# A change to a kernel

A Trainium2 kernel in Tile for eight cores. Each change is traced through the code before it is run; then its result is given, and at the end why.

## The inputs

From the reference program:

~~~python
kernel_name = 'mk_decoder_preln_d1_seqx_r8_b1c0e4'
~~~

The reference program's inputs, by name, type and shape, before any split over the cores:

~~~text
x: bfloat16 [16, 128, 256]
ctx_2048: bfloat16 [16, 128, 256]
L0_attn_W_qkv: bfloat16 [256, 768]
L0_attn_b_qkv: bfloat16 [768]
L0_attn_W_out: bfloat16 [256, 256]
L0_attn_b_out: bfloat16 [256]
L0_xattn_Wh: bfloat16 [2, 128, 128]
L0_xattn_wg_w: bfloat16 [256, 256]
L0_xattn_wo_w: bfloat16 [256, 256]
L0_xattn_gn_gamma: bfloat16 [256]
L0_xattn_gn_beta: bfloat16 [256]
L0_ffn_W_up: bfloat16 [256, 256]
L0_ffn_W_down: bfloat16 [256, 256]
L0_ffn_W_gate: bfloat16 [8, 256]
L0_ffn_W_expert: bfloat16 [256, 256]
~~~

## The kernel

This version passes the check below. Parts that the changes do not touch are left out, as marked.

~~~python
import numpy as np
import ml_dtypes
from concourse import bass, mybir
from concourse.libnrt import PhysicalAddress, logical_to_physical_core_id
from concourse.kernels.custom_comms.operand import get_peer_info
BF = mybir.dt.bfloat16
F32 = mybir.dt.float32
ALU = mybir.AluOpType
ACTF = mybir.ActivationFunctionType
AX = mybir.AxisListType
N_CORES = 8
NEG = -1e30
# ... lines 13 to 15 left out
def _constants():
    p = np.arange(128)
    k = np.arange(64)
    ident = np.eye(128)
    mask = np.where(k[None, :] <= (p % 64)[:, None], 0.0, NEG)
    par = np.stack([(p // 16) % 2 == 0, (p // 16) % 2 == 1], axis=1).astype(np.float64)
    blob = np.concatenate([ident, -ident, mask, par], axis=1).astype(ml_dtypes.bfloat16)
    gam = 1.0 - 2.0 ** (-5.0 - np.arange(2, dtype=np.float64))
    idx = np.arange(128, dtype=np.float64)
    expo = idx[None, :] - idx[:, None]
    D = np.where(expo[None] <= 0, gam[:, None, None] ** expo[None], 0.0)
    Dn = D / np.sqrt(D.sum(axis=-1))[:, None, :] / np.sqrt(128.0)
    dn_t = Dn.transpose(2, 0, 1)
    per = [dn_t[:, :, 64 * w : 64 * w + 64].reshape(128, 128) for w in range(2)]
    dn = np.concatenate([per[r % 2] for r in range(N_CORES)], axis=0).astype(np.float32)
    return blob, np.ascontiguousarray(dn)
def _pa(arm, logical):
    at = PhysicalAddress.from_phys(logical_to_physical_core_id(logical))
    return PhysicalAddress(arm.pa.node_id, at.rid, at.pnc)
def _bc(ap, n):
    return ap.unsqueeze(2).to_broadcast([ap.shape[0], ap.shape[1], n])
def _bm(ap, n):
    return ap.unsqueeze(1).to_broadcast([ap.shape[0], n, ap.shape[1]])
def kernel(tc, ins, outs):
    nc = tc.nc
    out = outs[0]
    blob, dn = _constants()
    c_blob = nc.inline_tensor(blob, name="c_blob")
    c_dn = nc.inline_tensor(dn, name="c_dn")
    V, A, P, T, S = nc.vector, nc.scalar, nc.gpsimd, nc.tensor, nc.sync
    ET = mybir.EngineType
    with tc.sbuf_pool(name="sb", bufs=1) as sb, tc.psum_pool(name="psr", bufs=8) as psr:
        def bank(name, cols=512, dt=F32):
            return psr.tile([128, cols], dt, name=name, tag="r")
        def tbank(name):
            return bank(name, 1024, BF)
        def sbt(name, shape, dt=BF):
            return sb.tile(shape, dt, name=name)
        def mm(o, l, r, start=False):
            T.matmul(o, lhsT=l, rhs=r, start=start, stop=True, skip_group_check=True)
        def w_tile(key):
            return sbt(key, [128, 2, 256])
        def w_load(eng, w, key):
            eng.dma_start(out=w[:, :, 0:256], in_=ins[key].rearrange("(k p) n -> p k n", p=128))
        x = sbt("x", [128, 2, 256])
        cst = sbt("cst", [128, 322])
        ident, negid, mask = cst[:, 0:128], cst[:, 128:256], cst[:, 256:320]
        wqkv = sbt("wqkv", [128, 2, 768])
        brow = sbt("brow", [1, 256])
        ctx = sbt("ctx", [128, 4, 256])
        wh = sbt("wh", [128, 2, 128])
        wout, wo, wg = w_tile("L0_attn_W_out"), w_tile("L0_xattn_wo_w"), w_tile("L0_xattn_wg_w")
        wup, wdn = w_tile("L0_ffn_W_up"), w_tile("L0_ffn_W_down")
        wex = sbt("wex", [128, 2, 256])
        wgt = sbt("wgt", [128, 2, 8])
        wgate = sbt("wgate", [8, 256])
        rows = sbt("rows", [6, 128])
        rows2 = sbt("rows2", [4, 128])
        bcol = sbt("bcol", [128, 6], F32)
        bvb = sbt("bvb", [128, 2])
        vcf = sbt("vcf", [128, 4], F32)
        dnt = sbt("dnt", [128, 128], F32)
        ones = sbt("ones", [128, 512])
        eps = sbt("eps", [128, 2], F32)
        vbd = sbt("vbd", [128, 4, 8, 34])
        parf = sbt("parf", [128, 2], F32)
        ev = sbt("ev", [128, 3, 128])
        fin = sbt("fin", [128, 16, 256])
        bsrc = ins["L0_attn_b_qkv"]
        qkv_src = ins["L0_attn_W_qkv"].rearrange("(k p) n -> p k n", p=128)
        S.dma_start(out=x[:], in_=ins["x"].rearrange("(t b) s f -> (b s) t f", b=2))
        A.dma_start(out=cst[:], in_=c_blob[:, :])
        S.dma_start(out=wqkv[:, :, 0:512], in_=qkv_src[:, :, 0:512])
        P.dma_start(out=rows[:], in_=bsrc.rearrange("(c p) -> c p", p=128))
        S.dma_start(out=wqkv[:, :, 512:768], in_=qkv_src[:, :, 512:768])
        S.dma_start(out=ctx[:], in_=ins["ctx_2048"].rearrange("b p f -> p b f"))
        P.dma_start(out=brow[:], in_=ins["L0_attn_b_out"][:].unsqueeze(0))
        w_load(S, wout, "L0_attn_W_out")
        S.dma_start(out=wh[:], in_=ins["L0_xattn_Wh"].rearrange("h d e -> d h e"))
        w_load(S, wo, "L0_xattn_wo_w")
        S.dma_start(out=rows2[0:2, :], in_=ins["L0_xattn_gn_gamma"].rearrange("(c p) -> c p", p=128))
        S.dma_start(out=rows2[2:4, :], in_=ins["L0_xattn_gn_beta"].rearrange("(c p) -> c p", p=128))
        w_load(S, wup, "L0_ffn_W_up")
        w_load(S, wdn, "L0_ffn_W_down")
        w_load(S, wg, "L0_xattn_wg_w")
        S.dma_start(out=wgate[:], in_=ins["L0_ffn_W_gate"][:, :])
# ... lines 102 to 108 stand in the diff
            V.memset(eps[:, 1:2], 1e-3)
            V.memset(vbd[:], 0.0)
            V.memset(vbd[0:64, :, :, 16:17], 1.0)
            V.memset(vbd[64:128, :, :, 33:34], 1.0)
            def warm(n, dep=None):
                wb = bank("warm")
                for _ in range(n):
                    l = ones[:, 0:128] if dep is None else dep
# ... lines 117 to 123 stand in the diff
            def stats(src):
                st = sb.tile([128, 6], F32, name="st", tag="st", bufs=4)
                V.bn_stats(out=st[:], in_=src)
                mv = sb.tile([128, 2], F32, name="mv", tag="mv", bufs=4)
                V.bn_aggr(out=mv[:], in_=st[:])
                return mv
            def std(mv):
                rs = sb.tile([128, 1], F32, name="rs", tag="rs", bufs=4)
                rsqrt(rs[:], mv[:, 1:2], 0)
                return rs
            def norm(dst, src, mv, rs):
                V.tensor_scalar(out=dst, in0=src, scalar1=mv[:, 0:1], scalar2=rs[:], op0=ALU.subtract, op1=ALU.mult)
            def tr2(src, name):
                ps = tbank(name)
                for k in range(2):
                    T.transpose(ps[:, 128 * k : 128 * k + 128], src[:, 128 * k : 128 * k + 128], ident)
                return ps[:, 0:256].rearrange("p (k n) -> p k n", k=2)
            xn = [sbt(f"xn{t}", [128, 256]) for t in range(2)]
            xnt = sbt("xnt", [128, 2, 256])
            mv0 = stats(x[:, 0, :])
            rs0 = std(mv0)
            mv1 = stats(x[:, 1, :])
            rs1 = std(mv1)
            bps = bank("bps", 1024, BF)
            T.transpose(bps[:, 0:6], rows[:, :], ident[0:6, 0:6])
            V.tensor_copy(out=bcol[:], in_=bps[:, 0:6])
            V.tensor_copy(out=bvb[:], in_=bps[:, 4:6])
            norm(xn[0][:], x[:, 0, :], mv0, rs0)
            norm(xn[1][:], x[:, 1, :], mv1, rs1)
            ss = [bank(f"S{j}") for j in range(4)]
            def mask_seed(j):
                mm(ss[j][:].rearrange("p (g n) -> p g n", g=8), ident, _bm(mask, 8), True)
            mask_seed(0)
            mask_seed(1)
            t0 = tr2(xn[0], "xnt0")
            V.tensor_copy(out=xnt[:, :, 0:128], in_=t0)
            t1 = tr2(xn[1], "xnt1")
            A.copy(out=xnt[:, :, 128:256], in_=t1)
            mask_seed(2)
            mask_seed(3)
            wrf = sbt("wrf", [128, 2], F32)
            wsum = sbt("wsum", [128, 2], F32)
            V.tensor_reduce(out=wrf[:], in_=wh[:], op=ALU.add, axis=AX.X)
            qt = [sbt(f"qt{f}", [128, 256]) for f in range(2)]
            kk = sbt("kk", [128, 2, 2, 256])
            kb = [bank(f"K{f}") for f in range(2)]
            qb = bank("Q")
            for f in range(2):
                for k in range(2):
                    mm(kb[f][:, 0:256], wqkv[:, k, 256 + 128 * f : 384 + 128 * f], xnt[:, k, :], k == 0)
            for f in range(2):
                for k in range(2):
                    mm(qb[:, 256 * f : 256 * f + 256], wqkv[:, k, 128 * f : 128 * f + 128], xnt[:, k, :], k == 0)
            def k_dve(f, e):
                V.tensor_scalar(out=kk[:, e, f, :], in0=kb[f][:, 0:256], scalar1=parf[:, e : e + 1], scalar2=None, op0=ALU.mult)
            A.activation(out=kk[:, 1, 1, :], in_=kb[1][:, 0:256], func=ACTF.Copy, scale=parf[:, 1:2])
            k_dve(0, 0)
            k_dve(0, 1)
            k_dve(1, 0)
            for f in range(2):
                A.activation(out=qt[f][:], in_=qb[:, 256 * f : 256 * f + 256], func=ACTF.Identity, bias=bcol[:, f : f + 1])
            vps = bank("V")
            wv = wqkv[:, :, 512:768].rearrange("p k (c e d) -> p k c e d", e=2, d=16)
            for g in range(4):
                for k in range(2):
                    for e in range(2):
                        mm(
                            vps[64 * e : 64 * e + 64, 128 * g : 128 * g + 128].rearrange("p (c d) -> p c d", c=8),
                            xnt[:, k, 64 * g : 64 * g + 64],
                            wv[:, k, :, e, :],
                            k == 0,
                        )
            for f in range(2):
                for t in range(2):
                    for j in range(4):
                        for bb in range(2):
                            r = slice(32 * j, 32 * j + 32)
                            c = slice(128 * t + 64 * bb, 128 * t + 64 * bb + 64)
                            g = 128 * (2 * t + f)
                            mm(
                                ss[j][64 * bb : 64 * bb + 64, g : g + 128].rearrange("p (e n) -> p e n", e=2),
                                qt[f][r, c],
                                kk[r, :, f, c],
                            )
            for e in range(2):
                r = slice(64 * e, 64 * e + 64)
                A.copy(out=vbd[r, :, :, 17 * e : 17 * e + 16], in_=vps[r].rearrange("p (g c d) -> p g c d", g=4, c=8))
            es, ets, etp, os_ = [], [], [], []
            def etr(j):
                ps = tbank(f"ET{j}")
                for g in range(4):
                    T.transpose(ps[:, 128 * g : 128 * g + 128], es[j][:, 128 * g : 128 * g + 128], ident)
                etp.append(ps)
            def eev(j):
                et = [sb.tile([128, 256], BF, name=f"et{t}", tag="et", bufs=8) for t in range(2)]
                for t in range(2):
                    V.tensor_copy(out=et[t][:], in_=etp[j][:, 256 * t : 256 * t + 256])
                ets.append(et)
            def pv(j, t):
                for f in range(2):
                    for bb in range(2):
                        pr = 4 * f + j
                        mm(
                            os_[t][64 * bb : 64 * bb + 64, 34 * pr : 34 * pr + 34],
                            ets[j][t][:, 128 * f + 64 * bb : 128 * f + 64 * bb + 64],
                            vbd[:, 2 * t + bb, pr, :],
                            True,
                        )
            cps = tbank("cps")
            for i in range(8):
                T.transpose(cps[:, 128 * i : 128 * i + 128], ctx[:, i // 2, 128 * (i % 2) : 128 * (i % 2) + 128], ident)
            xb = [bank(f"xb{t}") for t in range(2)]
            xbv = [xb[t][:, 0:256] for t in range(2)]
            def seed_a(t):
                mm(xbv[t], ident, x[:, t, :], True)
                mm(xbv[t], ones[0:1, 0:128], brow[:])
            def seed_b(t):
                for k in range(2):
                    mm(xbv[t], bvb[:, k : k + 1].to_broadcast([128, 128]), wout[:, k, :])
            def soft_max(j):
                m = sb.tile([128, 8], BF, name="m", tag="m", bufs=4)
                sv = ss[j][:].rearrange("p (g n) -> p g n", g=8)
                V.tensor_reduce(out=m[:], in_=sv, op=ALU.max, axis=AX.X)
                mm(sv, negid, _bc(m[:], 64))
            def soft_exp(j):
                e = sb.tile([128, 512], BF, name="e", tag="e", bufs=4)
                A.activation(out=e[:], in_=ss[j][:], func=ACTF.Exp, scale=0.25)
                es.append(e)
            seed_a(0)
            soft_max(0)
            soft_exp(0)
            seed_b(0)
            soft_max(1)
            soft_exp(1)
            wps = tbank("whT")
            T.transpose(wps[:, 0:4], rows2[:, :], ident[0:4, 0:4])
            for h in range(2):
                T.transpose(wps[:, 128 + 128 * h : 256 + 128 * h], wh[:, h, :], ident)
# ... lines 262 to 275 stand in the diff
            ctxt = sbt("ctxt", [128, 4, 2, 128])
            cpv = cps[:].rearrange("p (b h n) -> p b h n", b=4, h=2)
# ... lines 278 to 286 stand in the diff
            for h in range(2):
# ... lines 288 to 298 stand in the diff
                    mm(fill[:, 0:500], ones[:, 0:128], ones[:, 0:500], True)
            wr = sbt("wr", [128, 2])
            wmean = sbt("wmean", [128, 2, 2], F32)
            wgo = sbt("wgo", [128, 2, 257])
            wbo = sbt("wbo", [128, 2, 256])
            P.tensor_scalar(out=wr[:], in0=wrf[:], scalar1=-1.0 / 256, scalar2=1.0, op0=ALU.mult, op1=ALU.mult)
            for k in range(2):
                P.tensor_scalar(
                    out=wbo[:, k, :], in0=wo[:, k, :], scalar1=vcf[:, 2 + k : 3 + k], scalar2=1.0, op0=ALU.mult, op1=ALU.mult
                )
            at = [sbt(f"at{t}", [128, 256]) for t in range(2)]
            att = [sbt(f"att{t}", [128, 2, 128]) for t in range(2)]
            ovs = [os_[t][:, 0:272].rearrange("p (h d) -> p h d", h=16) for t in range(2)]
            rsum = [sbt(f"rsum{t}", [128, 16], F32) for t in range(2)]
            hps = [bank(f"H{h}") for h in range(2)]
            hh = [sbt(f"hh{h}", [128, 4, 128]) for h in range(2)]
            for h in range(2):
                mm(hps[h][:].rearrange("p (b n) -> p b n", b=4), gm[:, h, :], ctxt[:, :, h, :], True)
            for t in range(2):
                V.reciprocal(out=rsum[t][:], in_=ovs[t][:, :, 16])
            for t in range(2):
                V.tensor_tensor(
                    out=at[t][:].rearrange("p (h d) -> p h d", h=16), in0=ovs[t][:, :, 0:16], in1=_bc(rsum[t][:], 16), op=ALU.mult
                )
            for h in range(2):
                A.copy(out=hh[h][:], in_=hps[h][:].rearrange("p (b n) -> p b n", b=4))
            for t in range(2):
                V.tensor_copy(out=att[t][:], in_=tr2(at[t], f"att{t}"))
            for t in range(2):
                for k in range(2):
                    mm(xbv[t], att[t][:, k, :], wout[:, k, :])
            vw = sbt("vw", [128, 4, 2, 128])
            vb = sbt("vb", [128, 8])
            vbp = fill[:, 504:512]
            vwp = [bank(f"vw{b2}") for b2 in range(2)]
            def v_mm(b):
                for h in range(2):
                    i = 2 * (b % 2) + h
                    mm(vwp[b // 2][:, 128 * i : 128 * i + 128], ctxt[:, b, h, :], wh[:, h, :], True)
                    mm(vbp[:, 2 * b + h : 2 * b + h + 1], ctxt[:, b, h, :], wr[:, h : h + 1], True)
            for b in range(4):
                v_mm(b)
            keep_warm(1)
            xs = [sbt(f"xs{t}", [128, 256]) for t in range(2)]
            nm2 = [sbt(f"nm2{t}", [128, 1]) for t in range(2)]
            dg = [sbt(f"dg{t}", [128, 128]) for t in range(2)]
            xn2t = sbt("xn2t", [128, 2, 256])
            mv = [stats(xbv[0]), None]
            A.copy(out=xs[0][:], in_=xbv[0])
            rs = [std(mv[0]), None]
            mv[1] = stats(xbv[1])
            V.tensor_copy(out=xs[1][:], in_=xbv[1])
            rs[1] = std(mv[1])
            for t in range(2):
                V.tensor_scalar(out=nm2[t][:], in0=mv[t][:, 0:1], scalar1=-1.0, scalar2=None, op0=ALU.mult)
                V.tensor_scalar(out=dg[t][:], in0=ident, scalar1=rs[t][:], scalar2=None, op0=ALU.mult)
            for t in range(2):
                np_ = bank(f"xn2t{t}")
                for k in range(2):
                    o = np_[:, 128 * k : 128 * k + 128]
                    mm(o, xs[t][:, 128 * k : 128 * k + 128], dg[t][:], k == 0)
                for k in range(2):
                    o = np_[:, 128 * k : 128 * k + 128]
# ... lines 362 to 375 stand in the diff
                q, w = rank // 2, rank % 2
                for d in (1, 2, 3):
                    peer = get_peer_info(arm.pa, _pa(arm, base + 2 * ((q + d) % 4) + w))
                    cc.remote_dma(
                        ev[:, d - 1, :],
                        pm[:],
                        remote_sem=cc.sems[0],
                        pid=peer.peer_pid,
                        routing_id=peer.peer_routing_id,
                        dma_engine_mask=peer.peer_dma_mask,
# ... lines 386 to 529 stand in the diff
                root = _pa(arm, base)
                peer = get_peer_info(arm.pa, root)
                q, w = rank // 2, rank % 2
                for t in range(2):
                    for bb in range(2):
                        cc.remote_dma(
                            fin[64 * w : 64 * w + 64, 4 * q + 2 * t + bb, :],
                            res[t][64 * bb : 64 * bb + 64, :],
                            remote_sem=cc.sems[1 + 2 * t + bb],
                            pid=peer.peer_pid,
                            routing_id=peer.peer_routing_id,
                            dma_engine_mask=peer.peer_dma_mask,
                        )
                if rank == 0:
                    counts = [get_peer_info(_pa(arm, base + r), root).peer_dma_mask.bit_count() for r in range(N_CORES)]
                    fv = fin[:].rearrange("p (q b) f -> b p q f", q=4)
                    for i in range(4):
                        cc.wait_inc(cc.sems[1 + i], sum(counts), acquire=[fv[i]])
        ov = out.rearrange("(q b) s f -> b s q f", b=4)
        fv = fin[:].rearrange("p (q b) f -> b p q f", q=4)
        for i in range(4):
            S.dma_start(out=ov[i], in_=fv[i])
~~~

## The check

Each version is built for the chip and then run in the instruction-level simulator with its race detector on. The run must end, and the outputs must be finite and agree with the reference within bounds. A version can fail by a data race, a semaphore race, a deadlock, NaN or inf, wrong values, a read of memory that it has not written, or a refusal by the build. The simulator fills memory that was never written with NaN and refuses most reads of bytes that still belong to an earlier tile. Tile gives a tile its slot at its first write; tiles of one tag take their slots in the order in which the code first writes them, while other ready work may be reordered; a deadlock over slots is found when the kernel is built.

## Change 1, to the kernel above

~~~diff
--- before.py
+++ after.py
@@ -102,7 +102,11 @@
         w_load(S, wex, "L0_ffn_W_expert")
         pid = nc.sync.partition_id()
         S.dma_start(out=dnt[:], in_=c_dn[bass.ds(pid * 128, 128), :])
-        with tc.manual_schedule(engines={ET.PE, ET.Activation, ET.DVE, ET.Pool}):
+        P.memset(fin[:], 0.0)
+        with (
+            tc.collective(replica_groups=[list(range(N_CORES))], shared_outs=[ev[:], fin[:]], sems=5) as cc,
+            tc.manual_schedule(engines={ET.PE, ET.Activation, ET.DVE, ET.Pool}),
+        ):
             A.preload_act_table_set("natural_log_exp_and_others")
             V.memset(ones[:], 1.0)
             V.memset(eps[:, 0:1], 1e-5)
@@ -117,7 +121,6 @@
                     mm(wb[:], l, ones[:], True)
             warm(5)
             P.tensor_copy(out=parf[:], in_=cst[:, 320:322])
-            P.memset(fin[:], 0.0)
             def rsqrt(o, var, e, scale=1.0):
                 A.activation(out=o, in_=var, func=ACTF.Ln, bias=eps[:, e : e + 1], scale=scale)
                 A.activation(out=o, in_=o, func=ACTF.Exp, scale=-0.5)
@@ -262,14 +265,12 @@
             soft_max(2)
             soft_exp(2)
             etr(0)
-            seed_a(1)
             soft_max(3)
             soft_exp(3)
             etr(1)
             eev(0)
             etr(2)
             eev(1)
-            seed_b(1)
             etr(3)
             eev(2)
             eev(3)
@@ -278,9 +279,10 @@
             wht = sbt("wht", [128, 2, 128])
             A.copy(out=wht[:], in_=wps[:, 128:384].rearrange("p (h n) -> p h n", h=2))
             A.copy(out=vcf[:], in_=wps[:, 0:4])
-            A.copy(out=ctxt[:, 0:2], in_=cpv[:, 0:2])
+            for i in range(2):
+                A.copy(out=ctxt[:, 2 * i : 2 * i + 2], in_=cpv[:, 2 * i : 2 * i + 2])
             os_ += [bank(f"O{t}") for t in range(2)]
-            for j in range(2):
+            for j in range(3):
                 for t in range(2):
                     pv(j, t)
             gps = bank("G")
@@ -288,11 +290,10 @@
                 mm(gps[:, 128 * h : 128 * h + 128], wht[:, h, :], wht[:, h, :], True)
             gm = sbt("gm", [128, 2, 128])
             A.copy(out=gm[:], in_=gps[:, 0:256].rearrange("p (h n) -> p h n", h=2))
-            A.copy(out=ctxt[:, 2:4], in_=cpv[:, 2:4])
-            for t in range(2):
-                pv(2, t)
             for t in range(2):
                 pv(3, t)
+            seed_a(1)
+            seed_b(1)
             fill = bank("fill")
             def keep_warm(n):
                 for _ in range(n):
@@ -362,14 +363,12 @@
                     mm(o, nm2[t][:].to_broadcast([128, 128]), dg[t][:])
                 ce = A.copy if t == 0 else V.tensor_copy
                 ce(out=xn2t[:, :, 128 * t : 128 * t + 128], in_=np_[:, 0:256].rearrange("p (k n) -> p k n", k=2))
-        with tc.collective(replica_groups=[list(range(N_CORES))], shared_outs=[ev[:], fin[:]], sems=5) as cc:
-            with tc.manual_schedule(engines={ET.PE, ET.Activation, ET.DVE, ET.Pool}):
-                pp = bank("pp")
-                for b in range(4):
-                    for h in range(2):
-                        mm(pp[:, 64 * h : 64 * h + 64], hh[h][:, b, :], xn2t[:, h, 64 * b : 64 * b + 64], b == 0 and h == 0)
-                pm = sbt("pm", [128, 128])
-                V.tensor_tensor(out=pm[:], in0=pp[:, 0:128], in1=dnt[:], op=ALU.mult)
+            pp = bank("pp")
+            for b in range(4):
+                for h in range(2):
+                    mm(pp[:, 64 * h : 64 * h + 64], hh[h][:, b, :], xn2t[:, h, 64 * b : 64 * b + 64], b == 0 and h == 0)
+            pm = sbt("pm", [128, 128])
+            V.tensor_tensor(out=pm[:], in0=pp[:, 0:128], in1=dnt[:], op=ALU.mult)
             for arm in tc.SwitchCoreId([ET.Pool], n=128):
                 base = arm.logical - arm.logical % N_CORES
                 rank = arm.logical % N_CORES
@@ -386,144 +385,143 @@
                     )
                 froms = [get_peer_info(_pa(arm, base + 2 * ((q - d) % 4) + w), arm.pa) for d in (1, 2, 3)]
                 cc.wait_inc(cc.sems[0], sum(f.peer_dma_mask.bit_count() for f in froms), acquire=[ev[:]])
-            with tc.manual_schedule(engines={ET.PE, ET.Activation, ET.DVE, ET.Pool}):
-                V.tensor_copy(out=vb[:], in_=vbp)
-                for b2 in range(2):
-                    V.tensor_copy(out=vw[:, 2 * b2 : 2 * b2 + 2], in_=vwp[b2][:].rearrange("p (b h n) -> p b h n", b=2, h=2))
-                V.tensor_reduce(out=wsum[:], in_=wo[:], op=ALU.add, axis=AX.X)
+            V.tensor_copy(out=vb[:], in_=vbp)
+            for b2 in range(2):
+                V.tensor_copy(out=vw[:, 2 * b2 : 2 * b2 + 2], in_=vwp[b2][:].rearrange("p (b h n) -> p b h n", b=2, h=2))
+            V.tensor_reduce(out=wsum[:], in_=wo[:], op=ALU.add, axis=AX.X)
+            for i, sc in enumerate((-1.0 / 256, 1.0 / 256)):
+                P.tensor_scalar(out=wmean[:, i, :], in0=wsum[:], scalar1=sc, scalar2=1.0, op0=ALU.mult, op1=ALU.mult)
+            for k in range(2):
+                ga = vcf[:, k : k + 1]
+                P.tensor_scalar(out=wgo[:, k, 0:256], in0=wo[:, k, :], scalar1=wmean[:, 0, k : k + 1], scalar2=ga, op0=ALU.add, op1=ALU.mult)
+                P.tensor_scalar(out=wgo[:, k, 256:257], in0=wmean[:, 1, k : k + 1], scalar1=ga, scalar2=1.0, op0=ALU.mult, op1=ALU.mult)
+            rg = sbt("rg", [128, 2, 256])
+            gps = bank("gate")
+            for eb in range(2):
+                for k in range(2):
+                    mm(gps[:, 256 * eb : 256 * eb + 256], wg[:, k, 128 * eb : 128 * eb + 128], xn2t[:, k, :], k == 0)
+            A.activation(out=rg[:], in_=gps[:].rearrange("p (k n) -> p k n", k=2), func=ACTF.Relu)
+            gt_ps = tbank("gT")
+            for kd in range(2):
+                T.transpose(gt_ps[:, 8 * kd : 8 * kd + 8], wgate[:, 128 * kd : 128 * kd + 128], ident[0:8, 0:8])
+            V.tensor_copy(out=wgt[:], in_=gt_ps[:, 0:16].rearrange("p (k n) -> p k n", k=2))
+            wupt = sbt("wupt", [128, 2, 256])
+            wdnt = sbt("wdnt", [128, 2, 256])
+            for wt, src, ce in ((wupt, wup, A.copy), (wdnt, wdn, V.tensor_copy)):
+                wps = tbank("wT")
+                for kd in range(2):
+                    for ob in range(2):
+                        c = 256 * kd + 128 * ob
+                        T.transpose(wps[:, c : c + 128], src[:, ob, 128 * kd : 128 * kd + 128], ident)
+                ce(out=wt[:], in_=wps[:, 0:512].rearrange("p (k n) -> p k n", k=2))
+            keep_warm(1)
+            x2s = [sbt(f"x2s{t}", [128, 256], F32) for t in range(2)]
+            x2c = [sbt(f"x2c{t}", [128, 256], F32) for t in range(2)]
+            sm = [sbt(f"sm{t}", [128, 3], F32) for t in range(2)]
+            for t in range(2):
+                for eb in range(2):
+                    mm(xbv[t], rg[:, eb, 128 * t : 128 * t + 128], wbo[:, eb, :])
+            for t in range(2):
+                A.activation(out=x2s[t][:], in_=xbv[t], func=ACTF.Copy, accum_out=sm[t][:, 0:1])
                 for i, sc in enumerate((-1.0 / 256, 1.0 / 256)):
-                    P.tensor_scalar(out=wmean[:, i, :], in0=wsum[:], scalar1=sc, scalar2=1.0, op0=ALU.mult, op1=ALU.mult)
-                for k in range(2):
-                    ga = vcf[:, k : k + 1]
-                    P.tensor_scalar(out=wgo[:, k, 0:256], in0=wo[:, k, :], scalar1=wmean[:, 0, k : k + 1], scalar2=ga, op0=ALU.add, op1=ALU.mult)
-                    P.tensor_scalar(out=wgo[:, k, 256:257], in0=wmean[:, 1, k : k + 1], scalar1=ga, scalar2=1.0, op0=ALU.mult, op1=ALU.mult)
-                rg = sbt("rg", [128, 2, 256])
-                gps = bank("gate")
+                    P.tensor_scalar(out=sm[t][:, 1 + i : 2 + i], in0=sm[t][:, 0:1], scalar1=sc, scalar2=1.0, op0=ALU.mult, op1=ALU.mult)
+                P.tensor_scalar(out=x2c[t][:], in0=x2s[t][:], scalar1=sm[t][:, 1:2], scalar2=1.0, op0=ALU.add, op1=ALU.mult)
+            ps = bank("A")
+            mm(ps[:, 0:128], ident, pm[:], True)
+            for r in range(3):
+                mm(ps[:, 0:128], ident, ev[:, r, :])
+            keep_warm(2)
+            aabs = sbt("aabs", [128, 128])
+            amat = sbt("amat", [128, 2, 64])
+            A.activation(out=aabs[:], in_=ps[:, 0:128], func=ACTF.Abs)
+            V.tensor_scalar(out=amat[:].rearrange("p h n -> p (h n)"), in0=aabs[:], scalar1=1.0, scalar2=None, op0=ALU.max)
+            ot = [bank(f"ot{t}") for t in range(2)]
+            for t in range(2):
+                for bb in range(2):
+                    b = 2 * t + bb
+                    for eb in range(2):
+                        o = ot[t][:, 128 * eb + 64 * bb : 128 * eb + 64 * bb + 64]
+                        mm(o, vw[:, b, eb, :], amat[:, eb, :], bb == 0 and eb == 0)
+                        for h in range(2):
+                            mm(o, vb[:, 2 * b + h : 2 * b + h + 1].to_broadcast([128, 128]), amat[:, h, :])
+            ocs = [ot[t][:, 0:256].rearrange("p (e n) -> p e n", e=2) for t in range(2)]
+            z = [sbt(f"z{t}", [128, 2, 128]) for t in range(2)]
+            sq = [sbt(f"sq{t}", [128, 2, 128]) for t in range(2)]
+            rstd = [sbt(f"rstd{t}", [128, 1], F32) for t in range(2)]
+            x3c = [sbt(f"x3c{t}", [128, 256]) for t in range(2)]
+            x3 = [sbt(f"x3{t}", [128, 256], F32) for t in range(2)]
+            x3t = [sbt(f"x3t{t}", [128, 2, 128]) for t in range(2)]
+            v3 = [sbt(f"v3{t}", [128, 1], F32) for t in range(2)]
+            r3 = [sbt(f"r3{t}", [128, 1], F32) for t in range(2)]
+            jk = [sbt(f"jk{t}", [128, 256]) for t in range(2)]
+            ru = [sbt(f"ru{t}", [128, 2, 128]) for t in range(2)]
+            gt = [sbt(f"gt{t}", [128, 16], F32) for t in range(2)]
+            y = [sbt(f"y{t}", [128, 256], F32) for t in range(2)]
+            res = [sbt(f"res{t}", [128, 256]) for t in range(2)]
+            m3 = [sbt(f"m3{t}", [128, 1], F32) for t in range(2)]
+            p1 = [bank(f"p1{t}") for t in range(2)]
+            vp = bank("var")
+            for t in range(2):
+                A.activation(out=sq[t][:], in_=ocs[t], func=ACTF.Square)
+                V.tensor_tensor(out=z[t][:], in0=ocs[t], in1=rg[:, :, 128 * t : 128 * t + 128], op=ALU.mult)
+            for t in range(2):
                 for eb in range(2):
+                    mm(vp[:, t : t + 1], sq[t][:, eb, :], ones[:, 0:1], eb == 0)
+                rsqrt(rstd[t][:], vp[:, t : t + 1], 1, 1.0 / 256)
+                for eb in range(2):
+                    mm(p1[t][:, 0:257], z[t][:, eb, :], wgo[:, eb, :], eb == 0)
+            keep_warm(2)
+            tps = [None, None]
+            for t in range(2):
+                V.scalar_tensor_tensor(out=x3c[t][:], in0=p1[t][:, 0:256], scalar=rstd[t][:], in1=x2c[t][:], op0=ALU.mult, op1=ALU.add)
+                V.scalar_tensor_tensor(out=m3[t][:], in0=p1[t][:, 256:257], scalar=rstd[t][:], in1=sm[t][:, 2:3], op0=ALU.mult, op1=ALU.add)
+                P.tensor_scalar(out=x3[t][:], in0=x3c[t][:], scalar1=m3[t][:], scalar2=1.0, op0=ALU.add, op1=ALU.mult)
+            A.activation(out=jk[0][:], in_=x3c[0][:], func=ACTF.Square, accum_out=v3[0][:])
+            for t in range(2):
+                tps[t] = tr2(x3c[t], f"x3t{t}")
+            keep_warm(1)
+            A.copy(out=x3t[0][:], in_=tps[0])
+            V.tensor_copy(out=x3t[1][:], in_=tps[1])
+            rsqrt(r3[0][:], v3[0][:], 0, 1.0 / 256)
+            A.activation(out=jk[1][:], in_=x3c[1][:], func=ACTF.Square, accum_out=v3[1][:])
+            rsqrt(r3[1][:], v3[1][:], 0, 1.0 / 256)
+            lgs = [bank(f"lg{t}") for t in range(2)]
+            ups = [bank(f"up{t}") for t in range(2)]
+            exs = [bank(f"ex{t}") for t in range(2)]
+            for t in range(2):
+                for k in range(2):
+                    mm(lgs[t][:, 0:8], x3t[t][:, k, :], wgt[:, k, :], k == 0)
+                for ob in range(2):
                     for k in range(2):
-                        mm(gps[:, 256 * eb : 256 * eb + 256], wg[:, k, 128 * eb : 128 * eb + 128], xn2t[:, k, :], k == 0)
-                A.activation(out=rg[:], in_=gps[:].rearrange("p (k n) -> p k n", k=2), func=ACTF.Relu)
-                gt_ps = tbank("gT")
-                for kd in range(2):
-                    T.transpose(gt_ps[:, 8 * kd : 8 * kd + 8], wgate[:, 128 * kd : 128 * kd + 128], ident[0:8, 0:8])
-                V.tensor_copy(out=wgt[:], in_=gt_ps[:, 0:16].rearrange("p (k n) -> p k n", k=2))
-                wupt = sbt("wupt", [128, 2, 256])
-                wdnt = sbt("wdnt", [128, 2, 256])
-                for wt, src, ce in ((wupt, wup, A.copy), (wdnt, wdn, V.tensor_copy)):
-                    wps = tbank("wT")
-                    for kd in range(2):
-                        for ob in range(2):
-                            c = 256 * kd + 128 * ob
-                            T.transpose(wps[:, c : c + 128], src[:, ob, 128 * kd : 128 * kd + 128], ident)
-                    ce(out=wt[:], in_=wps[:, 0:512].rearrange("p (k n) -> p k n", k=2))
-                keep_warm(1)
-                x2s = [sbt(f"x2s{t}", [128, 256], F32) for t in range(2)]
-                x2c = [sbt(f"x2c{t}", [128, 256], F32) for t in range(2)]
-                sm = [sbt(f"sm{t}", [128, 3], F32) for t in range(2)]
-                for t in range(2):
-                    for eb in range(2):
-                        mm(xbv[t], rg[:, eb, 128 * t : 128 * t + 128], wbo[:, eb, :])
-                for t in range(2):
-                    A.activation(out=x2s[t][:], in_=xbv[t], func=ACTF.Copy, accum_out=sm[t][:, 0:1])
-                    for i, sc in enumerate((-1.0 / 256, 1.0 / 256)):
-                        P.tensor_scalar(out=sm[t][:, 1 + i : 2 + i], in0=sm[t][:, 0:1], scalar1=sc, scalar2=1.0, op0=ALU.mult, op1=ALU.mult)
-                    P.tensor_scalar(out=x2c[t][:], in0=x2s[t][:], scalar1=sm[t][:, 1:2], scalar2=1.0, op0=ALU.add, op1=ALU.mult)
-                ps = bank("A")
-                mm(ps[:, 0:128], ident, pm[:], True)
-                for r in range(3):
-                    mm(ps[:, 0:128], ident, ev[:, r, :])
-                keep_warm(2)
-                aabs = sbt("aabs", [128, 128])
-                amat = sbt("amat", [128, 2, 64])
-                A.activation(out=aabs[:], in_=ps[:, 0:128], func=ACTF.Abs)
-                V.tensor_scalar(out=amat[:].rearrange("p h n -> p (h n)"), in0=aabs[:], scalar1=1.0, scalar2=None, op0=ALU.max)
-                ot = [bank(f"ot{t}") for t in range(2)]
-                for t in range(2):
-                    for bb in range(2):
-                        b = 2 * t + bb
-                        for eb in range(2):
-                            o = ot[t][:, 128 * eb + 64 * bb : 128 * eb + 64 * bb + 64]
-                            mm(o, vw[:, b, eb, :], amat[:, eb, :], bb == 0 and eb == 0)
-                            for h in range(2):
-                                mm(o, vb[:, 2 * b + h : 2 * b + h + 1].to_broadcast([128, 128]), amat[:, h, :])
-                ocs = [ot[t][:, 0:256].rearrange("p (e n) -> p e n", e=2) for t in range(2)]
-                z = [sbt(f"z{t}", [128, 2, 128]) for t in range(2)]
-                sq = [sbt(f"sq{t}", [128, 2, 128]) for t in range(2)]
-                rstd = [sbt(f"rstd{t}", [128, 1], F32) for t in range(2)]
-                x3c = [sbt(f"x3c{t}", [128, 256]) for t in range(2)]
-                x3 = [sbt(f"x3{t}", [128, 256], F32) for t in range(2)]
-                x3t = [sbt(f"x3t{t}", [128, 2, 128]) for t in range(2)]
-                v3 = [sbt(f"v3{t}", [128, 1], F32) for t in range(2)]
-                r3 = [sbt(f"r3{t}", [128, 1], F32) for t in range(2)]
-                jk = [sbt(f"jk{t}", [128, 256]) for t in range(2)]
-                ru = [sbt(f"ru{t}", [128, 2, 128]) for t in range(2)]
-                gt = [sbt(f"gt{t}", [128, 16], F32) for t in range(2)]
-                y = [sbt(f"y{t}", [128, 256], F32) for t in range(2)]
-                res = [sbt(f"res{t}", [128, 256]) for t in range(2)]
-                m3 = [sbt(f"m3{t}", [128, 1], F32) for t in range(2)]
-                p1 = [bank(f"p1{t}") for t in range(2)]
-                vp = bank("var")
-                for t in range(2):
-                    A.activation(out=sq[t][:], in_=ocs[t], func=ACTF.Square)
-                    V.tensor_tensor(out=z[t][:], in0=ocs[t], in1=rg[:, :, 128 * t : 128 * t + 128], op=ALU.mult)
-                for t in range(2):
-                    for eb in range(2):
-                        mm(vp[:, t : t + 1], sq[t][:, eb, :], ones[:, 0:1], eb == 0)
-                    rsqrt(rstd[t][:], vp[:, t : t + 1], 1, 1.0 / 256)
-                    for eb in range(2):
-                        mm(p1[t][:, 0:257], z[t][:, eb, :], wgo[:, eb, :], eb == 0)
-                keep_warm(2)
-                tps = [None, None]
-                for t in range(2):
-                    V.scalar_tensor_tensor(out=x3c[t][:], in0=p1[t][:, 0:256], scalar=rstd[t][:], in1=x2c[t][:], op0=ALU.mult, op1=ALU.add)
-                    V.scalar_tensor_tensor(out=m3[t][:], in0=p1[t][:, 256:257], scalar=rstd[t][:], in1=sm[t][:, 2:3], op0=ALU.mult, op1=ALU.add)
-                    P.tensor_scalar(out=x3[t][:], in0=x3c[t][:], scalar1=m3[t][:], scalar2=1.0, op0=ALU.add, op1=ALU.mult)
-                A.activation(out=jk[0][:], in_=x3c[0][:], func=ACTF.Square, accum_out=v3[0][:])
-                for t in range(2):
-                    tps[t] = tr2(x3c[t], f"x3t{t}")
-                keep_warm(1)
-                A.copy(out=x3t[0][:], in_=tps[0])
-                V.tensor_copy(out=x3t[1][:], in_=tps[1])
-                rsqrt(r3[0][:], v3[0][:], 0, 1.0 / 256)
-                A.activation(out=jk[1][:], in_=x3c[1][:], func=ACTF.Square, accum_out=v3[1][:])
-                rsqrt(r3[1][:], v3[1][:], 0, 1.0 / 256)
-                lgs = [bank(f"lg{t}") for t in range(2)]
-                ups = [bank(f"up{t}") for t in range(2)]
-                exs = [bank(f"ex{t}") for t in range(2)]
-                for t in range(2):
-                    for k in range(2):
-                        mm(lgs[t][:, 0:8], x3t[t][:, k, :], wgt[:, k, :], k == 0)
-                    for ob in range(2):
-                        for k in range(2):
-                            mm(ups[t][:, 128 * ob : 128 * ob + 128], wupt[:, k, 128 * ob : 128 * ob + 128], x3t[t][:, k, :], k == 0)
-                    for k in range(2):
-                        mm(exs[t][:, 0:256], x3t[t][:, k, :], wex[:, k, :], k == 0)
-                upv = [ups[t][:, 0:256].rearrange("p (k n) -> p k n", k=2) for t in range(2)]
-                def gate1(t):
-                    g = gt[t]
-                    V.max(out=g[:, 0:8], in_=lgs[t][:, 0:8])
-                    V.tensor_tensor(out=g[:, 8:9], in0=g[:, 1:2], in1=g[:, 0:1], op=ALU.subtract)
-                    A.activation(out=g[:, 9:10], in_=g[:, 8:9], func=ACTF.Exp, scale=r3[t][:])
-                gate1(0)
-                V.tensor_scalar(out=ru[0][:], in0=upv[0], scalar1=0.0, scalar2=None, op0=ALU.max)
-                gate1(1)
-                A.activation(out=ru[1][:], in_=upv[1], func=ACTF.Relu)
-                dps = [bank(f"dn{t}") for t in range(2)]
-                for t in range(2):
-                    for ob in range(2):
-                        mm(dps[t][:, 0:256], ru[t][:, ob, :], wdnt[:, ob, :], ob == 0)
-                for t in range(2):
-                    V.tensor_scalar(out=gt[t][:, 10:11], in0=gt[t][:, 9:10], scalar1=1.0, scalar2=None, op0=ALU.add)
-                for t in range(2):
-                    V.reciprocal(out=gt[t][:, 11:12], in_=gt[t][:, 10:11])
-                for t in range(2):
-                    V.scalar_tensor_tensor(
-                        out=gt[t][:, 12:13], in0=gt[t][:, 10:11], scalar=gt[t][:, 11:12], in1=r3[t][:], op0=ALU.mult, op1=ALU.mult
-                    )
-                for t in range(2):
-                    V.scalar_tensor_tensor(out=y[t][:], in0=exs[t][:, 0:256], scalar=gt[t][:, 12:13], in1=x3[t][:], op0=ALU.mult, op1=ALU.add)
-                for t in range(2):
-                    V.scalar_tensor_tensor(out=res[t][:], in0=dps[t][:, 0:256], scalar=r3[t][:], in1=y[t][:], op0=ALU.mult, op1=ALU.add)
+                        mm(ups[t][:, 128 * ob : 128 * ob + 128], wupt[:, k, 128 * ob : 128 * ob + 128], x3t[t][:, k, :], k == 0)
+                for k in range(2):
+                    mm(exs[t][:, 0:256], x3t[t][:, k, :], wex[:, k, :], k == 0)
+            upv = [ups[t][:, 0:256].rearrange("p (k n) -> p k n", k=2) for t in range(2)]
+            def gate1(t):
+                g = gt[t]
+                V.max(out=g[:, 0:8], in_=lgs[t][:, 0:8])
+                V.tensor_tensor(out=g[:, 8:9], in0=g[:, 1:2], in1=g[:, 0:1], op=ALU.subtract)
+                A.activation(out=g[:, 9:10], in_=g[:, 8:9], func=ACTF.Exp, scale=r3[t][:])
+            gate1(0)
+            V.tensor_scalar(out=ru[0][:], in0=upv[0], scalar1=0.0, scalar2=None, op0=ALU.max)
+            gate1(1)
+            A.activation(out=ru[1][:], in_=upv[1], func=ACTF.Relu)
+            dps = [bank(f"dn{t}") for t in range(2)]
+            for t in range(2):
+                for ob in range(2):
+                    mm(dps[t][:, 0:256], ru[t][:, ob, :], wdnt[:, ob, :], ob == 0)
+            for t in range(2):
+                V.tensor_scalar(out=gt[t][:, 10:11], in0=gt[t][:, 9:10], scalar1=1.0, scalar2=None, op0=ALU.add)
+            for t in range(2):
+                V.reciprocal(out=gt[t][:, 11:12], in_=gt[t][:, 10:11])
+            for t in range(2):
+                V.scalar_tensor_tensor(
+                    out=gt[t][:, 12:13], in0=gt[t][:, 10:11], scalar=gt[t][:, 11:12], in1=r3[t][:], op0=ALU.mult, op1=ALU.mult
+                )
+            for t in range(2):
+                V.scalar_tensor_tensor(out=y[t][:], in0=exs[t][:, 0:256], scalar=gt[t][:, 12:13], in1=x3[t][:], op0=ALU.mult, op1=ALU.add)
+            for t in range(2):
+                V.scalar_tensor_tensor(out=res[t][:], in0=dps[t][:, 0:256], scalar=r3[t][:], in1=y[t][:], op0=ALU.mult, op1=ALU.add)
             for arm in tc.SwitchCoreId([ET.Pool], n=128):
                 base = arm.logical - arm.logical % N_CORES
                 rank = arm.logical % N_CORES
~~~

### Trace

1. Hunks in order.
 - H1: `P.memset(fin[:], 0.0)` moves above the scheduled region. `tc.collective(... sems=5) as cc` opens there, together with one `tc.manual_schedule`.
 - H2: the old memset after `parf` goes.
 - H3: `seed_a(1)` and `seed_b(1)` leave the softmax stretch (bank xb1, tag "r").
 - H4: both halves of `ctxt` are copied together, and `pv` runs j = 0..2 before G.
 - H5: the later `ctxt[:, 2:4]` copy and `pv(2, t)` go; `seed_a(1)`, `seed_b(1)` land after `pv(3, t)` and before `fill`.
 - - H6: the old collective header and the second schedule header go; pp and pm move out one level.
 - H7: the third schedule header goes; its body is re-indented, and both `SwitchCoreId` loops now sit inside the manual schedule.

2. H1, H2: can a peer's write to `fin` land before the local zeroing? The write is `cc.remote_dma(fin[64 * w : ...], ...)` in the last arm. The memset stands in code before `tc.collective(... shared_outs=[ev[:], fin[:]] ...)`, and the collective names `fin` as shared. So the region is declared after its local writer, in the same order as before the change. Leaving the memset at its old line would have put a local write inside the open collective; the diff removes that copy. The memset has a new Pool neighbour, `P.tensor_copy(out=parf[:], ...)`, which touches different bytes. `ev` has no local writer in either version and is read only by `mm(ps[:, 0:128], ident, ev[:, r, :])`, after `acquire=[ev[:]]`.

3. Does opening the collective early disturb its semaphores? `cc.sems[0]` is raised by the three exchange DMAs and met by one wait. `sems[1..4]` are raised by 1 + 2t + bb, that is 1, 2, 3, 4, and each has one wait in rank 0. None of these lines changes, and no block inside the region reuses a semaphore. At q = 0, w = 0 the targets are base + 2, 4, 6 and the sources are (0 − d) % 4 = 3, 2, 1, so base + 6, 4, 2. The three slots d − 1 are distinct. The counts still match.

4. H3, H5: is xb1 seeded before anything accumulates into it? The new order on PE is `seed_a(1)`: `mm(xbv[t], ident, x[:, t, :], True)`, then the `brow` row, then `seed_b(1)` over `bvb` and `wout`. Later come `mm(xbv[t], att[t][:, k, :], wout[:, k, :])` and, last, the `rg`/`wbo` sums. Only the first has start true. By the Trainium skill's PSUM page, a start clears the written bits of its own 2 KiB bank on the quadrants written. The starts in between (H0, H1, att0, att1, fill, vw, xn2t0, xn2t1, pp, gate, gT, wT) go to other banks while xb1 is live, so its sums survive. The page also says matmuls start and complete in program order, so the seed precedes the adds. Operands `x`, `brow`, `bvb` and `wout` are all written earlier: three by DMA, `bvb` by `V.tensor_copy(out=bvb[:], ...)`.

5. Slots of tag "r", eight of them, with the moved first write.
 - Start: warm, bps, S0, S1, xnt0, xnt1, S2, S3 make eight. K0, K1, Q, V take the places of warm, bps, xnt0, xnt1, whose last uses are earlier in code.
 - cps needs one of K0, K1, Q, V. Their readers (`k_dve`, the `kk` activation, the `qt` activations, the `vbd` copies) precede it. Then xb0 and whT: S0..S3, cps, xb0, whT are seven.
 - ET0 is the eighth. ET1 needs a place, and S0 goes after `soft_exp(0)`, which is already issued. ET2 and ET3 use S1 and S2, whose `soft_exp` lines precede them.
 - At ET3, without xb1: cps, xb0, whT, ET0..ET3 are seven. The old code had xb1 as the eighth, so pressure falls.
 - O0 is the eighth. O1 needs one: ET0 is released by `eev(0)`, which stands earlier on DVE.
 - G comes next, by which time the ET banks are released by `eev(0..3)`. Live: xb0, cps, whT, O0, O1, G, six. xb1 makes seven, H0 eight; cps and whT are released by ACT copies written above.
 - - H0, H1: xb0, xb1, O0, O1, H0, H1 are six, with G released by the `gm` copy.
 No first write waits for an instruction behind itself.

6. H4: could ACT and PE wait on each other? ACT runs `wht`, `vcf`, `ctxt` twice, then `gm`. The `ctxt` copies need only the eight `cps` transposes, issued long before. PE runs `pv(0..2)`, then G from `wht`, then `pv(3)`, then the seeds. G needs `wht`, which is first on ACT; `gm` needs G. The chain runs forward. The loop over i in (0, 1) covers `ctxt[:, 0:2]` and `ctxt[:, 2:4]`, the whole tile, before H0 and H1 read `ctxt[:, :, h, :]`.

7. `pv` at j = 2: `ets[2]` comes from `eev(2)`, printed above it. Output columns are 34·(4f + j), so 68 and 204 with width 34, disjoint from j = 3 at 102 and 238. The highest column is 34·7 + 34 = 272, within the bank. Each has start true and accumulates nothing, so clearing the bits of finished columns does no harm; the skill says data stays. Tag "et" needs 4 × 2 = 8 tiles and has bufs=8.

8. H6, H7: can Pool block itself now that its order is fixed through both switches? Before the first arm Pool has done `parf`, `wr` and `wbo`. The arm sends `pm[:]`, written by DVE from pp and `dnt`. Pp depends on `hh` and `xn2t`, produced by PE, ACT and DVE, with no later Pool operand. The wait needs the peers' `pm`, built likewise. Only afterwards come `wmean`, `wgo`, `x2c` and `x3`, none of which feeds any `pm`. Every core can send before it waits, so no ring of waits forms.

9. DVE after the switch: `V.tensor_copy(out=vb[:], in_=vbp)` reads fill columns 504:512, while `keep_warm` writes 0:500 of the same bank from PE. Is that a collision? Both name one tile, and Tile orders same-bank pairs of two engines within a tensor. The data of 504:512 is not overwritten, only its bits.

10. Late slots: xb0, xb1, fill, vw0, vw1, pp, gate, gT are eight. The wT tiles then use pp, vw0, vw1, released by DVE lines above. At the end lg, up, ex for two t and dn0, dn1 make eight, and fill's last use is the `keep_warm(1)` before them. The re-indented lines match the removed ones in operand, start flag and order.

11. Does a `SwitchCoreId` inside `manual_schedule` build? No printed line shows that nesting, and the Trainium skill does not say. Nothing printed forbids it, so it remains a residual risk and not a finding.

12. Weighing: no printed step produces a fault. The riskiest new access is the remote write into `fin` under a collective opened early, closed by the hoisted `P.memset(fin[:], 0.0)`. Next is the later first write of xb1, closed by the seeds preceding the `att` matmuls with a slot free. The forecast is a pass, with a build refusal or a deadlock over the nested switch as the remaining doubt.

Verdict before the run: it passes the check (chance of passing: 77 in 100).

### Result

The version passed the check.

## Why change 1 passed

A near version failed with a data race:

~~~text
concourse.bass_interp.WorkerRaceCondition: Worker process crashed during simulation: 1 (exit code 1)
Worker 1 raised bass_rust.RaceCondition: Multi-core race on fin_125: prior op issued by core 0, current op issued by core 5 (detected on core 0)
WRITE(fin_125) without proper synchronization with prior op WRITE(fin_125) which is core 0 Pool instruction #8, but this WRITE is only synchronized with core 0 Pool instructions through #4.
Prior Instruction I-165 :  PL Memset wait:S[DMAHOSTGEN0_88]>=16 out=[dt.bfloat16@fin_125_set:[[4096, 128], [1, 4096]]] mode=Const constant=0  update:S[Pool_88]++1 layer=timed_kernel
[cut]
~~~

From that version to this one:

~~~diff
--- before.py
+++ after.py
@@ -103,4 +103,5 @@
         pid = nc.sync.partition_id()
         S.dma_start(out=dnt[:], in_=c_dn[bass.ds(pid * 128, 128), :])
+        P.memset(fin[:], 0.0)
         with (
             tc.collective(replica_groups=[list(range(N_CORES))], shared_outs=[ev[:], fin[:]], sems=5) as cc,
@@ -121,5 +122,4 @@
             warm(5)
             P.tensor_copy(out=parf[:], in_=cst[:, 320:322])
-            P.memset(fin[:], 0.0)
             def rsqrt(o, var, e, scale=1.0):
                 A.activation(out=o, in_=var, func=ACTF.Ln, bias=eps[:, e : e + 1], scale=scale)
~~~

The place most easily broken is the zeroing of `fin` now that `tc.collective(... shared_outs=[ev[:], fin[:]], sems=5)` opens near the start. Core 0's `P.memset(fin[:], 0.0)` must precede every peer's `cc.remote_dma(fin[64 * w : 64 * w + 64, ...], ...)` into core 0. The hoisted memset stands before the collective opens, so the cores' synchronization on entry covers it.

The near version had the memset after `P.tensor_copy(out=parf[:], ...)`, inside the collective. Its message names the pair: core 0's Pool instruction #8, I-165, a memset of 4096 elements (16 × 256) on 128 partitions, against core 5's write, synchronized only through Pool #4. Likely #4 belongs to the entry; the printed text does not say.

Nothing later supplies the order. Core 5 has q = 2, w = 1 and receives `ev` from ranks 3, 1 and 7, while core 0 sends to 2, 4 and 6. Odd and even ranks never exchange before the final write. The rule, from the message and the two versions' code: a local write to a shared output that peers later write must come before the collective's entry, unless another signal orders it.

The xb1 move holds because `seed_a(1)` starts that bank before the `att` sums.

The trace in hindsight. The forecast was right. Step 2 decided it: it named the hoisted memset and saw that the old line would leave "a local write inside the open collective". It did not name the cross-core synchronization on entry, nor that ranks 0 and 5 exchange nothing earlier. Its "new Pool neighbour" is false: the `parf` copy stood directly before the memset in the old code too; only their order is reversed.

Step 8 is false where it takes the wait for a Pool wait that `wmean`, `wgo`, `x2c` and `x3` must follow ("Only afterwards come"): `cc.wait_inc` here executes nothing and holds no Pool instruction; later accesses of `ev` wait for the count, namely the `ev[:, r, :]` matmuls. Its conclusion of no ring still holds.

The recounts stand: 1 to 4 for the semaphores, 272 for the columns, eight slots. Step 11's open doubt, `SwitchCoreId` inside `manual_schedule`, is settled for the build and simulator by the pass. Chip behaviour: not run.

To carry over. When a change opens a collective earlier, check that every local write to a shared output that peers later write stands before the opening; otherwise look, rank by rank, for another signal that orders the completed local write before the write of each peer.
